# A change to a kernel

A Trainium2 kernel in raw Bass. Each change is traced through the code before it is run; then its result is given, and at the end why.

## The inputs

The reference program's inputs, by name, type and shape:

~~~text
x: float32 [3125, 128]
src: int32 [50000]
dst: int32 [50000]
edge_attr_32: float32 [50000, 32]
L0_gnn_W1: float32 [512, 128]
L0_gnn_b1: float32 [512]
L0_gnn_W2: float32 [128, 512]
L0_gnn_b2: float32 [128]
L1_gnn_epsilon: float32 [1]
L1_gnn_We: float32 [32, 128]
L1_gnn_be: float32 [128]
L1_gnn_W1: float32 [128, 128]
L1_gnn_b1: float32 [128]
L1_gnn_g1: float32 [128]
L1_gnn_beta1: float32 [128]
L1_gnn_W2: float32 [128, 128]
L1_gnn_b2: float32 [128]
L1_gnn_g2: float32 [128]
L1_gnn_beta2: float32 [128]
L2_gnn_W1: float32 [128, 128]
L2_gnn_b1: float32 [128]
L2_gnn_W2: float32 [128, 128]
L2_gnn_b2: float32 [128]
L3_gnn_Mw: float32 [3, 128, 256]
L3_gnn_Mb: float32 [3, 128]
L3_gnn_Uw: float32 [3, 128, 1664]
L3_gnn_Ub: float32 [3, 128]
L3_gnn_bn_g: float32 [3, 128]
L3_gnn_bn_b: float32 [3, 128]
L3_gnn_mix_w: float32 [3, 128, 128]
L3_gnn_mix_b: float32 [3, 128]
L3_gnn_ln_g: float32 [3, 128]
L3_gnn_ln_b: float32 [3, 128]
~~~

## The kernel

This version passes the check below. Parts that the changes do not touch are left out, as marked.

~~~python
from contextlib import ExitStack
import numpy as np
import concourse.bass as bass
from concourse import mybir
F32 = mybir.dt.float32
BF16 = mybir.dt.bfloat16
F16 = mybir.dt.float16
I32 = mybir.dt.int32
ALU = mybir.AluOpType
ACT = mybir.ActivationFunctionType
AX = mybir.AxisListType
RMAX = bass.bass_isa.ReduceOp.max
ds = bass.ds
P = 128
N = 3125
E = 50000
D = 128
NB = -(-N // P)
NP = NB * P
HID = 512
HC = HID // P
AE = 33
WD = 64
NW = NP // WD
# ... lines 25 to 30 stand in the diff
ROUND = 12582912.0
BN_EPS = 1e-5
CB = 512
NCB = -(-NP // CB)
LT = 768
LC = 512
TW = 3
TC = 4
EC = 9
ET = 3
EG = -(-(-(-E // P)) // EC)
NT = -(-(-(-E // P)) // ET)
EL = -(-E // P) - EC * (EG - 1)
ETURNS = [NB // 3, (EG - 2 - 3 * (NB // 3)) // 3]
assert EG - 2 == 3 * sum(ETURNS) and -(-E // P) <= TC * P
EP0 = 3 * EC
V_X3, V_LAYER = 18, 5
S_X3, S_LAYER = 6, 2
MM3 = 5 * NB + 7
# ... lines 50 to 81 left out
def gnn_kernel(nc, ins, out):
# ... lines 83 to 88 left out
    with ExitStack() as ctx:
        def sb(name, shape, dt):
            return ctx.enter_context(nc.sbuf_tensor(name, shape, dt))
        def sem(name):
            return ctx.enter_context(nc.semaphore(name))
# ... lines 94 to 103 left out
        deg = sb("deg", [P, NB], F32)
# ... lines 105 to 108 left out
        d_self = sb("d_self", [P, NB], F32)
        root = sb("root", [P, NB], F32)
        dinv = sb("dinv", [P, NB], F32)
        rdeg = sb("rdeg", [P, NB], F32)
        log4 = sb("log4", [P, NB], F32)
        inv4 = sb("inv4", [P, NB], F32)
        ones = sb("ones", [P, P], F32)
        end_idx = sb("end_idx", [P, NB], I32)
        end_f = sb("end_f", [P, NB], F32)
        some = sb("some", [P, NB], F32)
# ... lines 119 to 176 left out
        sums = sbb("sums", [P, NW], F32)
        most = sbb("most", [P, 2], F32)
# ... lines 179 to 192 left out
        cum = sbb("cum", [P, NB + 1], F32)
        bctx.close()
        hs = sb("hs", [P, NB, 6, D], BF16)
        slab = [sb(f"slab{i}", [P, NB * P], BF16) for i in range(3)]
        slab_rest = sb("slab_rest", [P, NB * P], BF16)
        agg = sb("agg", [P, NB, D], F32)
# ... lines 199 to 211 left out
        ends = hs[:].rearrange("p b s f -> p (b s f)").bitcast(F32)[:, 0:NB * 2 * D].rearrange(
            "p (b s f) -> p b s f", b=NB, s=2)
        own_max = hs[:].rearrange("p b s f -> p (b s f)").bitcast(F32)[:, NB * 2 * D:NB * 3 * D].rearrange(
# ... lines 215 to 253 left out
        s_part0 = sem("s_part0")
# ... lines 255 to 259 left out
        s_before = sem("s_before")
        s_most = sem("s_most")
# ... lines 262 to 290 left out
        s_mid = sem("s_mid")
        s_hs = sem("s_hs")
# ... lines 293 to 298 left out
        s_trc = sem("s_trc")
        s_mm = sem("s_mm")
        s_res = sem("s_res")
        s_xt = sem("s_xt")
        s_xc = sem("s_xc")
        s_gm = sem("s_gm")
        s_g = sem("s_g")
        s_mix_now = sem("s_mix_now")
        s_shifted = sem("s_shifted")
        s_mix_row = sem("s_mix_row")
        s_ones16 = sem("s_ones16")
        s_mixed = sem("s_mixed")
        s_leak = sem("s_leak")
        s_rstd = sem("s_rstd")
        s_leaked = sem("s_leaked")
        s_added = sem("s_added")
        s_norm = sem("s_norm")
        s_hid = sem("s_hid")
        s_hidr = sem("s_hidr")
# ... lines 318 to 323 stand in the diff
        s_merged = sem("s_merged")
        s_y = sem("s_y")
        s_e = sem("s_e")
        s_grp = sem("s_grp")
        s_bu = sem("s_bu")
        s_ab = sem("s_ab")
        s_a_out = sem("s_a_out")
        s_gat = [sem(f"s_gat{i}") for i in range(RING)]
        s_run = sem("s_run")
        s_idx = sem("s_idx")
        s_last_turned = sem("s_last_turned")
        s_carry_t = sem("s_carry_t")
        s_carry_back = sem("s_carry_back")
        s_carry = sem("s_carry")
        s_carry_mm = sem("s_carry_mm")
        s_own = sem("s_own")
        s_sel = sem("s_sel")
        s_sel_turned = sem("s_sel_turned")
        s_sel_copy = sem("s_sel_copy")
# ... lines 343 to 365 left out
        def bank(i):
            return psum[:, i * 512:(i + 1) * 512]
# ... lines 368 to 379 left out
        def beside_edges(eng, c, body, group, normal=None, unroll=False, opening=None):
            first, before = (3 * sum(ETURNS[0:c]), sum(ETURNS[0:c]))
            def turn(i, edges, past):
                for s in range(3):
# ... lines 384 to 387 left out
                    elif body is not None:
                        body(3 * i + s, s, i)
                    if edges:
                        group(3 * i + (first + s), s, i + before, EC)
# ... lines 392 to 401 left out
            if c == 1:
                group(EG - 2, 0, sum(ETURNS), EC)
                group(EG - 1, 1, sum(ETURNS), EL)
# ... lines 405 to 407 left out
                elif body is not None or normal is not None:
# ... lines 409 to 416 left out
        def _(sp):
# ... lines 418 to 433 left out
            def counts(c, n):
                sp.wait_ge(s_spmm, NB * c + 3)
                sp.sem_inc(s_past, 1)
# ... lines 437 to 465 left out
            sp.wait_ge(s_rows, V_X3)
            sp.dma_start(x3_dram, x[:]).then_inc(s_x3, 16)
            for l in range(LAYERS):
                for i in range(NG):
                    sp.wait_ge(s_g, NG * l + i + 1)
                    sp.dma_start(a_dram[GB * i * P:(GB * i + GB) * P, :].rearrange("(b p) f -> p b f", p=P),
                                 g[:, GB * i:GB * i + GB, :]).then_inc(s_a_out, 16)
# ... lines 473 to 481 left out
                sp.wait_ge(s_hs, 10 * l + 30)
                sp.dma_start(agg[:].rearrange("p b f -> p (b f)"), sel_dram).then_inc(s_sel_in, 16)
# ... lines 484 to 505 left out
            sp.wait_ge(s_rows, V_X3 + V_LAYER * LAYERS + 2)
# ... lines 507 to 513 left out
        def _(pool):
            pool.sem_inc(s_tile, TW)
            pool.sem_inc(s_count, 1)
            pool.sem_inc(s_part1, 2)
            pool.sem_inc(s_store0, 16)
            pool.sem_inc(s_store1, 16)
            pool.sem_inc(s_ef_mm, 3 * ET)
            pool.sem_inc(s_ef, ET)
            pool.sem_inc(s_erun, EP0)
            for slot in range(3):
                pool.sem_inc(s_eout[slot], 16)
            pool.sem_inc(s_rest_used, 1)
            pool.sem_inc(s_spmm, 3)
            pool.sem_inc(s_agg, 3)
            pool.sem_inc(s_ut, 2)
            pool.sem_inc(s_vtr, 1)
            pool.sem_inc(s_var, 4)
            pool.sem_inc(s_vturned, 1)
            pool.sem_inc(s_vmm, 1)
            pool.sem_inc(s_take, 3)
            pool.sem_inc(s_vu, 1)
            pool.sem_inc(s_grp, NG)
            for slot in range(RING):
                pool.sem_inc(s_st[slot], 16)
            pool.sem_inc(s_prime, 1)
            nc.gpsimd.memset(ones[:], 1.0).then_inc(s_node, 1)
# ... lines 540 to 552 left out
                                    base=1, pattern=[[-1, P]], channel_multiplier=1).then_inc(s_const, 1)
            nc.gpsimd.affine_select(out=corner[:], in_=identity[:], compare_op=ALU.not_equal, fill=1.0,
                                    base=1 - P, pattern=[[-P, P]], channel_multiplier=1).then_inc(s_const, 1)
            pool.wait_ge(s_const, 9)
            nc.gpsimd.affine_select(out=identity[:], in_=identity[:], compare_op=ALU.not_equal, fill=1.0,
                                    base=0, pattern=[[-1, P]], channel_multiplier=1).then_inc(s_const, 1)
            nc.gpsimd.memset(far_row[:, 0:D], FAR)
            nc.gpsimd.memset(far_row[:, D:2 * D], -FAR)
            nc.gpsimd.memset(eps[:, 0:1], BN_EPS)
            nc.gpsimd.memset(eps[:, 1:2], 1e-30)
            nc.gpsimd.iota(iota_p[:], [[1, P]], base=0, channel_multiplier=0,
                           allow_small_or_imprecise_dtypes=True)
            nc.gpsimd.memset(carry_t[:, 0, 0:1], -MARK)
            nc.gpsimd.memset(carry_t[:, 1, 0:1], MARK).then_inc(s_const, 1)
            pool.wait_ge(s_row_idx, 1)
            for b in range(NB):
                nc.gpsimd.indirect_dma_start(
                    row_dst[:, b, :], None, ins["in_dst_pt"],
                    bass.IndirectOffsetOnAxis(ap=row_idx[:, b:b + 1], axis=0)).then_inc(s_row_dst, 16)
# ... lines 572 to 577 stand in the diff
            pool.wait_ge(s_end_idx, 1)
            for b in range(NB):
                nc.gpsimd.indirect_dma_start(
                    edge_sum[:, b, :], None, sums_dram,
                    bass.IndirectOffsetOnAxis(ap=end_idx[:, b:b + 1], axis=0)).then_inc(s_eends, 16)
            for l in range(LAYERS):
                pool.wait_ge(s_a_out, 16 * NG * l + 16 * NG)
                def gather(first, k):
                    slot, n = k % RING, len(cols_of(k)) if isinstance(first, int) and first == 0 else Q
                    pool.wait_ge(s_const, N_CONST)
                    pool.wait_ge(s_idx, GT * l + first + (k + 1))
                    pool.sem_inc(s_past, 1)
                    for j in range(n):
                        nc.gpsimd.indirect_dma_start(
                            rows_g[:, slot, j, :], None, a_dram,
                            bass.IndirectOffsetOnAxis(ap=idx_now[:, slot, j:j + 1], axis=0)).then_inc(s_gat[slot], 16)
                for k in range(RING):
                    gather(0, k)
                with pool.Fori(0, TURNS) as turn:
# ... lines 597 to 604 left out
                for b in range(NB):
                    nc.gpsimd.indirect_dma_start(
                        ends[:, b, :, :].rearrange("p s f -> p (s f)"), None, scan_dram,
                        bass.IndirectOffsetOnAxis(ap=end_idx[:, b:b + 1], axis=0)).then_inc(s_ends[b // GB], 16)
                for j in range(NCB):
                    at = slice(4 * j, min(NB, 4 * j + 4))
                    pool.wait_ge(s_leaked, NCB * l + j + 1)
                    nc.gpsimd.tensor_tensor(agg[:, at, :], agg[:, at, :], x[:, at, :], ALU.add).then_inc(s_added, 1)
        @block.vector
        def _(dve):
            made = [0]
            def step(ins_):
                made[0] += 1
                ins_.then_inc(s_dve, 1)
                dve.wait_ge(s_dve, made[0])
# ... lines 620 to 623 left out
            V.memset(cum[:, 0:1], 0.0)
# ... lines 625 to 628 left out
            V.tensor_scalar(in_use[:], lane[:], float(NW), None, ALU.is_lt)
            dve.wait_ge(s_places, 1)
            V.tensor_scalar(upto[:], places[:, 0:P], lane[:, 0:1], None, ALU.is_ge)
# ... lines 632 to 634 left out
            step(V.tensor_reduce(bounds[:], passed[:], AX.X, ALU.add))
            step(V.tensor_tensor(steps[:], bounds[:, 1:2], bounds[:, 0:1], ALU.subtract))
# ... lines 637 to 646 left out
            step(V.tensor_tensor(since[:], until[:], steps[:], ALU.subtract))
            step(V.scalar_tensor_tensor(offset[:], since[:], float(TW), bounds[:, 0:1], ALU.mult, ALU.subtract))
            V.tensor_scalar(minus_offset[:], line_ones[:, 0:P], offset[:, 0:1], -1.0, ALU.mult, ALU.mult)
            step(V.tensor_scalar(chosen_f[:], turn_of[:], since[:, 0:1], None, ALU.is_ge))
# ... lines 651 to 666 left out
            for c in range(TC):
                last = V.tensor_scalar(pick[:, c, :], tile_at[:], lane[:, 0:1], float(c * P), ALU.subtract,
# ... lines 669 to 672 left out
            V.tensor_copy(ranges[:, 1:NW + 1], bank(1)[:, P:P + NW]).then_inc(s_ranges, 1)
            V.tensor_copy(last_now[:, 0:1], dst_pt[:, T - 1:T])
            step(V.tensor_scalar(last_now[:, 1:2], dst_pt[:, T - 1:T], -float(KEYS), None, ALU.add))
            dve.wait_ge(s_const, 5)
            for k in range(2):
                ins_ = V.tensor_scalar(row_below[:, k * KEYS:(k + 1) * KEYS], key_row[:], last_now[:, k:k + 1], None,
                                       ALU.is_ge)
            ins_.then_inc(s_row_below, 1)
            dve.wait_ge(s_ranges, 1)
            turns = dve.value_load(ranges[0:1, NW:NW + 1], min_val=1, max_val=LT // TW)
            dve.wait_ge(s_row_count, 1)
            step(V.tensor_scalar(row_f[:], bank(0)[:, 0:NB], float(P - 1), None, ALU.min))
            V.tensor_copy(row_idx[:], row_f[:]).then_inc(s_row_idx, 1)
            dve.wait_ge(s_tables, 1)
            with dve.Fori(0, turns) as i:
                for j in range(TW):
                    at = (TW * i + j).with_bounds(min_val=0, max_val=LT - 1)
                    dve.wait_ge(s_tile, TW * i + (j + 1))
                    V.tensor_scalar(onehot_lane[:, j, :], lane_row[:], lane_at[:, ds(at, 1)], None, ALU.is_equal)
                    V.tensor_scalar(onehot_key[:, j, :], key_row[:], key_at[:, ds(at, 1)], None,
                                    ALU.is_equal).then_inc(s_oh, 1)
# ... lines 694 to 699 stand in the diff
            step(V.tensor_copy(mask_pt[:], prev_pt[:]))
            V.tensor_tensor(mask_pt[:], dst_ptf[:], mask_pt[:], ALU.is_equal)
            step(V.tensor_tensor(last_f[:, 0, :], last_f[:, 0, :], last_f[:, 1, :], ALU.is_equal))
# ... lines 703 to 714 stand in the diff
            def flat(tile):
                return tile[:].rearrange("p b f -> p (b f)")
            groups_done = [0]
            def by_groups(op):
                for b in range(NB):
                    ins_ = op(b)
                    if b % GB == GB - 1:
                        ins_.then_inc(s_group, 1)
# ... lines 723 to 739 stand in the diff
                return tile[:, ds(b, 1), :].rearrange("p a f -> p (a f)")
            def edge_chain(e, slot, use, n):
                for j in range(n):
                    before = esum[:, slot, j - 1, :] if j else esum[:, (slot - 1) % 3, EC - 1, :]
                    if j % ET == 0:
                        dve.wait_ge(s_prime, 1)
                        dve.wait_ge(s_ef, ET * e + (ET + j // ET + 1))
                    dve.wait_ge(s_prime, 1)
                    dve.wait_ge(s_erun, EC * e + (EP0 + j))
                    V.scalar_tensor_tensor(esum[:, slot, j, :], before, same[:, ds(EC * e + j, 1)],
                                           esum[:, slot, j, :], ALU.mult, ALU.add).then_inc(s_erun, 1)
            def normal_rows(i, part, n=3):
                now = slice(3 * i, 3 * i + n)
                if part == 3:
                    dve.wait_ge(s_fin, 4 * (3 * i + n) + finished[0])
                    for k in range(n):
                        last = V.bn_aggr(row(mv, 3 * i + k), row(stats, 3 * i + k))
                    last.then_inc(s_ln_stats, 1)
                elif part == 0:
                    dve.wait_ge(s_ln_std, i + 1)
                    V.reciprocal(rstd[:, now], std[:, now]).then_inc(s_ln_rstd, 1)
                    dve.wait_ge(s_ln_rstd, i + 1)
                    for k in range(n):
                        last = V.tensor_scalar(row(x, 3 * i + k), row(agg, 3 * i + k), row(mv, 3 * i + k)[:, 0:1],
                                               rstd[:, ds(3 * i + k, 1)], ALU.subtract, ALU.mult)
                    last.then_inc(s_ln_x, 1)
                elif part == 1:
                    dve.wait_ge(s_ln_hi, i + 1)
                    V.tensor_tensor(agg[:, now, :], x[:, now, :], hs[:, now, 3, :], ALU.subtract).then_inc(s_ln_rest, 1)
                else:
                    dve.wait_ge(s_ln_mid, i + 1)
                    V.tensor_tensor(hs[:, now, 5, :], agg[:, now, :], hs[:, now, 4, :], ALU.subtract).then_inc(s_ln_lo, 1)
# ... lines 772 to 775 left out
            def gather_sums(c, *finish, behind=None, late=0):
                def take(b, slot, turn):
                    dve.wait_ge(s_spmm, NB * c + b + 4)
                    V.tensor_reduce(row(agg, b), bank(slot)[:, 0:3 * D].rearrange("p (s f) -> p f s", s=3),
                                    AX.X, ALU.add).then_inc(s_agg, 1)
                    dve.wait_ge(s_agg, NB * c + b + 4)
                    for j, next_step in enumerate(finish):
                        if j:
                            dve.wait_ge(s_fin, len(finish) * b + (finished[0] + j))
                        next_step(b, row(agg, b)).then_inc(s_fin, 1)
                if c == 0:
                    beside_edges(dve, c, take, edge_chain)
                elif c == 1:
# ... lines 789 to 805 left out
            def layer_norm(source, stds):
                if source is not None:
                    for b in range(NB):
                        last = V.bn_stats(stats[:, b, :], source[:, b, :])
                    step(last)
                for b in range(NB):
                    last = V.bn_aggr(mv[:, b, :], stats[:, b, :])
                last.then_inc(s_rows, 1)
                dve.wait_ge(s_std, stds)
                step(V.reciprocal(rstd[:], std[:]))
            def normalized(target, source):
                return lambda b: V.tensor_scalar(target[:, b, :], source[:, b, :], mv[:, b, 0:1], rstd[:, b:b + 1],
                                                 ALU.subtract, ALU.mult)
            def chunk_stats(source, i):
                return V.bn_stats(cstats[:, i, :], source[:, i * CB:min(N, (i + 1) * CB)])
            def batch_norm(gamma, beta, stds):
                V.bn_aggr(cmv[:], cstats[:].rearrange("p a b -> p (a b)")).then_inc(s_rows, 1)
                dve.wait_ge(s_std, stds)
                step(V.reciprocal(cscale[:], cstd[:]))
                step(V.tensor_tensor(cscale[:], cscale[:], gamma, ALU.mult))
                step(V.tensor_tensor(cshift[:], cmv[:, 0:1], cscale[:], ALU.mult))
                V.tensor_tensor(cshift[:], beta, cshift[:], ALU.subtract).then_inc(s_rows, 1)
            def results(base, n, take):
# ... lines 829 to 836 stand in the diff
            V.tensor_tensor(std[:], end_f[:], deg[:], ALU.subtract)
            step(V.tensor_scalar(end_f[:], end_f[:], float(EP), -1.0, ALU.min, ALU.add))
            step(V.tensor_scalar(pk[:], end_f[:], -float((T - 1) // 2), 1.0 / T, ALU.add, ALU.mult))
            step(V.tensor_scalar(pk[:], pk[:], ROUND, None, ALU.add))
            step(V.tensor_scalar(pk[:], pk[:], -ROUND, None, ALU.add))
            step(V.scalar_tensor_tensor(std[:], pk[:], float(T), std[:], ALU.mult, ALU.subtract))
            V.scalar_tensor_tensor(pk[:], std[:], 0.5, pk[:], ALU.is_ge, ALU.mult)
            step(V.tensor_scalar(end_f[:], end_f[:], -float(EP), None, ALU.add))
# ... lines 845 to 852 stand in the diff
            dve.wait_ge(s_store1, 16 * NB + 16)
            dve.wait_ge(s_zero_row, 16)
            V.tensor_scalar(same, mask_pt[:], -1.0, None, ALU.is_ge)
            V.tensor_scalar(same_turn[:], mask_turn[:, 0, :], -1.0, None, ALU.is_ge)
# ... lines 857 to 863 stand in the diff
            dve.sem_inc(s_sel, 1)
            dve.sem_inc(s_rows, 1)
# ... lines 866 to 872 stand in the diff
                        lambda b, rows: V.scalar_tensor_tensor(rows, rows, 0.0, row(x, b), ALU.max, ALU.add),
                        lambda b, rows: V.bn_stats(row(stats, b), rows))
            dve.sem_inc(s_rows, 2)
            dve.wait_ge(s_eends, 16 * NB)
            def result_of(base, r, take):
                dve.wait_ge(s_mm, base + (r + 1))
                take(r, bank(3 + r % 3)[:, P:2 * P]).then_inc(s_res, 1)
                dve.wait_ge(s_res, base + (r + 1))
            def first_hidden(b):
                r = b - 3
                if r >= 0:
                    result_of(NB, r, lambda r, ps: V.tensor_scalar(blk(ft, r), ps, cols[:, 0:1], None, ALU.add))
                    if r % (CB // P) == CB // P - 1 or r == NB - 1:
                        ins_ = chunk_stats(ft, r // (CB // P))
                        if r == NB - 1:
                            step(ins_)
            gather_sums(2, plus(edge_sum),
                        lambda b, rows: V.scalar_tensor_tensor(rows, row(x, b), one_eps[:, 0:1], rows,
                                                               ALU.mult, ALU.add),
                        behind=first_hidden, late=3)
            dve.sem_inc(s_rows, 1)
            batch_norm(cols[:, 1:2], cols[:, 2:3], 3)
            for i in range(NCB):
                c = slice(i * CB, min(NP, (i + 1) * CB))
# ... lines 897 to 903 left out
            for b in range(NB):
                dve.wait_ge(s_mm, 2 * NB + NCB + b + 1)
                V.tensor_tensor(agg[:, b, :], bank(4 + b % 2)[:, 0:D], x[:, b, :], ALU.add).then_inc(s_res, 1)
                dve.wait_ge(s_res, 2 * NB + NCB + b + 1)
                last = V.bn_stats(stats[:, b, :], agg[:, b, :])
            step(last)
            layer_norm(None, 5)
            by_groups(normalized(x, agg))
            split(2, x, 0)
            ahead = NB // 3 + 1
            def leaky_and_split(b):
# ... lines 915 to 920 left out
                if 0 <= r < NB:
                    dve.wait_ge(s_ln_hi, ahead + r + 1)
                    V.tensor_tensor(agg[:, r, :], g[:, r, :], hs[:, r, 3, :], ALU.subtract).then_inc(s_ln_rest, 1)
                r = b - 5
                if 0 <= r < NB:
                    dve.wait_ge(s_ln_mid, ahead + r + 1)
                    V.tensor_tensor(hs[:, r, 5, :], agg[:, r, :], hs[:, r, 4, :], ALU.subtract).then_inc(s_ln_lo, 1)
            gather_sums(3, plus(x), times(rdeg), behind=leaky_and_split, late=5)
            dve.wait_ge(s_ln_lo, ahead + NB)
            dve.sem_inc(s_r1, NG)
            dve.sem_inc(s_hs, NG)
            dve.sem_inc(s_rows, 2)
            def layer_out(b):
                r = b - 3
                if 0 <= r < NB:
                    result_of(4 * NB + NCB, r, lambda r, ps: V.tensor_tensor(agg[:, r, :], ps, rows3[:, 2, :], ALU.add))
                    step(V.tensor_tensor(agg[:, r, :], agg[:, r, :], x[:, r, :], ALU.add))
                    step(V.bn_stats(stats[:, r, :], agg[:, r, :]))
                    V.bn_aggr(mv[:, r, :], stats[:, r, :]).then_inc(s_ln_stats, 1)
                r = b - 4
                if 0 <= r < NB:
                    dve.wait_ge(s_ln_std, ahead + r + 1)
                    step(V.reciprocal(rstd[:, r:r + 1], std[:, r:r + 1]))
                    V.tensor_scalar(x[:, r, :], agg[:, r, :], mv[:, r, 0:1], rstd[:, r:r + 1], ALU.subtract,
# ... lines 945 to 947 left out
            dve.sem_inc(s_rows, 3)
            lrows, lcols = weights["L3_rows"], weights["L3_cols"]
            def take_g(l, i):
                dve.wait_ge(s_gm, NG * l + i + 1)
                at = 2048 + 1024 * (i % 2)
                V.tensor_copy(flat(g)[:, GB * D * i:GB * D * (i + 1)], psum[:, at:at + GB * D]).then_inc(s_g, 1)
# ... lines 954 to 965 left out
            for l in range(LAYERS):
# ... lines 967 to 972 left out
                V.tensor_copy(cstats[:, 0, 0:1], dinv[:, 0:1]).then_inc(s_rows, 1)
                V.tensor_tensor(ft[:], flat(g), flat(g), ALU.mult).then_inc(s_rows, 1)
                dve.wait_ge(s_rows, told(2))
                split(2 * l + 4, g, 0)
                split(2 * l + 5, ft[:].rearrange("p (b f) -> p b f", b=NB), 3)
                dve.wait_ge(s_lw, 16 * len(LATER) * l + 16 * len(LATER))
                dve.wait_ge(s_ab, NB * l + NB)
                def both_sums(b, odd):
                    n = NB * l + b
                    dve.wait_ge(s_spmm, n + (NB * 5 + 4))
                    for k in range(2):
                        last = V.tensor_reduce(var_tmp[:, k, :], bank(2 + 2 * odd + k)[:, 0:3 * D].rearrange(
                            "p (s f) -> p f s", s=3), AX.X, ALU.add)
                    last.then_inc(s_agg, 1)
                def variances(b):
# ... lines 988 to 997 left out
                    V.tensor_tensor(var_tmp[:, 3, :], var_tmp[:, 1, :], var_tmp[:, 2, :], ALU.subtract).then_inc(
# ... lines 999 to 1002 left out
                def take_part(b):
# ... lines 1004 to 1008 left out
                    V.scalar_tensor_tensor(u0, ps[:, D:2 * D], log4[:, ds(b, 1)], u0, ALU.mult, ALU.add).then_inc(
                        s_take, 1)
                    dve.wait_ge(s_take, 3 * n + 4)
                    V.scalar_tensor_tensor(u0, ps[:, 2 * D:3 * D], inv4[:, ds(b, 1)], u0, ALU.mult,
# ... lines 1013 to 1017 left out
                def columns(turn, k):
# ... lines 1019 to 1026 left out
                    for j in range(n):
# ... lines 1028 to 1039 left out
                        V.scalar_tensor_tensor(at[:, D:2 * D], before[:, D:2 * D], mark, rows,
                                               ALU.subtract, ALU.min).then_inc(s_run, 1)
# ... lines 1042 to 1072 left out
                def merge(i, part):
                    at = slice(GB * i, GB * i + GB)
                    if part == 0:
                        dve.wait_ge(s_own, PAIRS * l + min(PAIRS, (GB * i + GB + 1) // 2))
                        dve.wait_ge(s_ends[i], 16 * GB * l + 16 * GB)
                        V.tensor_tensor(ends[:, at, 0, :], ends[:, at, 0, :], own_max[:, at, :], ALU.max)
                    elif part == 1:
# ... lines 1080 to 1086 left out
                for i in range(PAIRS):
                    at = slice(2 * i, min(NB, 2 * i + 2))
# ... lines 1089 to 1095 left out
                for b in range(NB):
                    if b == GB:
                        take_part(NB - 1)
                        dve.wait_ge(s_vu, NB * l + (NB + 1))
                    if b % GB < 4 and b // GB + 1 < NG:
                        merge(b // GB + 1, b % GB)
# ... lines 1102 to 1105 left out
                    step(V.scalar_tensor_tensor(u, ps[:, D:2 * D], log4[:, b:b + 1], blk(ft2, b), ALU.mult, ALU.add))
                    step(V.scalar_tensor_tensor(u, ps[:, 2 * D:3 * D], inv4[:, b:b + 1], u, ALU.mult, ALU.add))
# ... lines 1108 to 1121 left out
                step(V.tensor_tensor(row_rest, row_sum, row_hi, ALU.subtract))
                step(V.tensor_copy(row_mid, row_rest))
                step(V.tensor_tensor(row_lo, row_rest, row_mid, ALU.subtract))
# ... lines 1125 to 1128 left out
                def stats_of(j):
                    dve.wait_ge(s_added, NCB * l + j + 1)
                    for b in range(4 * j, min(NB, 4 * j + 4)):
                        ins_ = V.bn_stats(stats[:, b, :], agg[:, b, :])
                    return ins_
                for j in range(NCB):
                    at = slice(4 * j, min(NB, 4 * j + 4))
                    rows, ps = agg[:, at, :], bank(j)[:, 0:(at.stop - at.start) * D].rearrange("p (b f) -> p b f", f=D)
# ... lines 1137 to 1143 left out
                last.then_inc(s_rows, 1)
                dve.wait_ge(s_std, S_LAYER * l + (S_X3 + 2))
                step(V.reciprocal(rstd[:], std[:]))
# ... lines 1147 to 1149 left out
                def on_group(k):
                    return lrows[:, k:k + 1, :].to_broadcast([P, GB, D])
                for i in range(NG + 3):
                    now, past = slice(GB * i, GB * i + GB), slice(GB * i - GB, GB * i)
                    if i < NG:
                        dve.wait_ge(s_norm, NG * l + i + 1)
                        scaled = told_by(V.tensor_tensor(agg[:, now, :], agg[:, now, :], on_group(3), ALU.mult))
                    if 1 <= i <= NG:
                        dve.wait_ge(s_e, NG * l + i)
                        V.scalar_tensor_tensor(x[:, past, :], g[:, past, :], -1.0, agg[:, past, :], ALU.add,
                                               ALU.max).then_inc(s_grp, 1)
                    if i < NG:
                        dve.wait_ge(s_dve, scaled)
                        shifted = told_by(V.tensor_tensor(agg[:, now, :], agg[:, now, :], on_group(4), ALU.add))
                    if i < NG:
                        dve.wait_ge(s_dve, shifted)
                        V.tensor_scalar(g[:, now, :], agg[:, now, :], 0.0, None, ALU.min).then_inc(s_y, 1)
# ... lines 1167 to 1170 left out
            step(V.tensor_tensor(flat(agg), flat(g), flat(x), ALU.add))
            layer_norm(agg, S_X3 + S_LAYER * LAYERS + 1)
            by_groups(normalized(x, agg))
        @block.scalar
        def _(act):
# ... lines 1176 to 1189 left out
            with act.Fori(0, NB) as b:
                for h in range(2):
# ... lines 1192 to 1197 left out
                    A.activation(half(part_now[0], h), now, ACT.Copy,
                                 accum_out=sums[:, ds(2 * b + h, 1)]).then_inc(s_part0, 1)
# ... lines 1200 to 1204 left out
                    if h == 0:
# ... lines 1206 to 1208 left out
                        for k in range(2):
                            last = A.activation(below[:, k, :], rows, ACT.Relu, bias=node[:, k, ds(b, 1)], scale=-1.0,
                                                accum_out=above[:, k, ds(b, 1)])
                        last.then_inc(s_count, 1)
                act.wait_ge(s_part0, 2 * b + 2)
# ... lines 1214 to 1216 left out
            def split(n, source, at, groups=None, between=None):
                for i in range(NG):
                    group = slice(GB * i, GB * i + GB)
                    if groups is not None:
                        act.wait_ge(s_group, groups + (i + 1))
                    A.copy(hs[:, group, at, :], source[:, group, :]).then_inc(s_hi, 1)
                    if between:
                        between()
                for i in range(NG):
                    group = slice(GB * i, GB * i + GB)
                    act.wait_ge(s_r1, NG * n + (i + 1))
                    A.copy(hs[:, group, at + 1, :], agg[:, group, :]).then_inc(s_mid, 1)
                    if between:
                        between()
# ... lines 1231 to 1233 left out
                    if b >= 2:
                        act.wait_ge(s_mm, mms + (b - 1))
                    A.copy(turned[:, b % 2, 0:width], bank(b % 2)[:, 0:width]).then_inc(s_trc, 1)
            def edge_features(e, slot, use, n):
                act.wait_ge(s_prime, 1)
                act.wait_ge(s_eout[slot], 16 * use + 16)
                act.wait_ge(s_prime, 1)
                act.wait_ge(s_erun, EC * e + (EP0 - 2 * EC + 1))
                for q in range(-(-n // ET)):
                    m = min(ET, n - ET * q)
                    act.wait_ge(s_prime, 1)
                    act.wait_ge(s_ef_mm, ET * e + (3 * ET + q + 1))
                    A.activation(esum[:, slot, ET * q:ET * q + m, :].rearrange("p j f -> p (j f)"),
                                 bank(5 + q)[:, 0:m * D], ACT.Relu).then_inc(s_ef, 1)
                act.wait_ge(s_prime, 1)
                act.wait_ge(s_erun, EC * e + (EP0 + n))
                act.dma_start(sums_dram[0:EP, :].rearrange("(p t) f -> p t f", p=P)[:, ds(EC * e, n), :],
                              esum[:, slot, 0:n, :]).then_inc(s_eout[slot], 16)
# ... lines 1252 to 1262 stand in the diff
            for i in range(NB + 1):
                if i < NB:
                    act.wait_ge(s_tr, i + 1)
                    if i >= 2:
                        act.wait_ge(s_hid, i - 1)
                    A.copy(turned[:, i % 2, 0:D], bank(i % 2)[:, 0:D]).then_inc(s_trc, 1)
                if i >= 1:
                    b = i - 1
                    act.wait_ge(s_hid, b + 1)
                    if b >= 2:
                        act.wait_ge(s_mm, b - 1)
                    for k in range(HC):
                        last = A.activation(hidden[:, b % 2, k, :], bank(2 + b % 2)[:, k * P:(k + 1) * P], ACT.Relu,
                                            bias=weights["L0_b1"][:, k:k + 1])
                    last.then_inc(s_hidr, 1)
            act.wait_ge(s_rows, 4)
            sel_groups = [0]
            def copy_sel():
                i = sel_groups[0]
                if i < NG:
                    act.wait_ge(s_sel_turned, i + 1)
                    at = 1024 * (i % 2)
                    A.copy(ft[:, GB * P * i:GB * P * (i + 1)], psum[:, at:at + GB * P]).then_inc(s_sel_copy, 1)
                sel_groups[0] += 1
            def normal_rows(i, part, n=3):
                now = ds(3 * i, n)
                if part == 0:
                    act.wait_ge(s_ln_stats, i + 1)
                    A.activation(std[:, now], mv[:, now, 1:2].rearrange("p b s -> p (b s)"), ACT.Sqrt,
                                 bias=eps[:, 0:1]).then_inc(s_ln_std, 1)
                    act.wait_ge(s_ln_x, i + 1)
                    A.copy(hs[:, now, 3, :], x[:, now, :]).then_inc(s_ln_hi, 1)
                elif part == 1:
                    act.wait_ge(s_ln_rest, i + 1)
                    A.copy(hs[:, now, 4, :], agg[:, now, :]).then_inc(s_ln_mid, 1)
            split(1, g, 0, between=copy_sel)
# ... lines 1299 to 1303 left out
            act.sem_inc(s_std, 1)
# ... lines 1305 to 1320 left out
            act.wait_ge(s_rows, 9)
            for i in range(7):
                c = slice(i * 512, min(NP, (i + 1) * 512))
                A.activation(ft[:, c], ft[:, c], ACT.Relu, bias=cshift[:, 0:1], scale=cscale[:, 0:1]).then_inc(s_z, 1)
            root_of(10, cstd[:], cmv[:, 1:2], 0)
            act.wait_ge(s_rows, 11)
            for b in range(NB):
                if b >= 2:
                    act.wait_ge(s_mm, 2 * NB + 7 + b - 1)
                A.activation(turned[:, b % 2, 0:D], ft2[:, b * P:(b + 1) * P], ACT.Relu, bias=cshift[:, 0:1],
                             scale=cscale[:, 0:1]).then_inc(s_trc, 1)
            root_of(12, std[:], mv[:, :, 1], 0)
            split(2, x, 0, groups=NG)
            ahead = NB // 3 + 1
            for i in range(NB + 3):
# ... lines 1336 to 1338 left out
                if 0 <= r < NB:
                    act.wait_ge(s_ln_x, ahead + r + 1)
                    A.copy(hs[:, r, 3, :], g[:, r, :]).then_inc(s_ln_hi, 1)
                r = i - 3
                if r >= 0:
                    act.wait_ge(s_ln_rest, ahead + r + 1)
                    A.copy(hs[:, r, 4, :], agg[:, r, :]).then_inc(s_ln_mid, 1)
            act.sem_inc(s_hi, NG)
            act.sem_inc(s_mid, NG)
            for i in range(NB + 2):
# ... lines 1349 to 1351 left out
                if r >= 0:
                    act.wait_ge(s_ln_stats, ahead + r + 1)
                    A.activation(std[:, r:r + 1], mv[:, r, 1:2], ACT.Sqrt, bias=eps[:, 0:1]).then_inc(s_ln_std, 1)
            act.sem_inc(s_std, 1)
            def copy_xt(l, i):
                act.wait_ge(s_xt, NG * l + i + 1)
                at = 1024 * (i % 2)
                A.copy(ft2[:, GB * P * i:GB * P * (i + 1)], psum[:, at:at + GB * P]).then_inc(s_xc, 1)
            for i in range(NG):
                copy_xt(0, i)
            for l in range(LAYERS):
# ... lines 1363 to 1374 left out
                act.wait_ge(s_rows, told(1))
                split(2 * l + 4, g, 0, between=take_bu)
                act.wait_ge(s_rows, told(2))
                split(2 * l + 5, ft[:].rearrange("p (b f) -> p b f", b=NB), 3, between=take_bu)
                assert taken[0] == NB
                def deviations(b):
# ... lines 1381 to 1383 left out
                    A.activation(std_now[:], var_now[:], ACT.Sqrt, bias=eps[:, 1:2]).then_inc(s_std_now, 1)
# ... lines 1385 to 1410 left out
                for j in range(NCB):
                    at = slice(4 * j, min(NB, 4 * j + 4))
                    act.wait_ge(s_mixed, NCB * l + j + 1)
                    A.mul(agg[:, at, :], bank(j)[:, 0:(at.stop - at.start) * D].rearrange("p (b f) -> p b f", f=D),
                          0.01).then_inc(s_leak, 1)
                root_of(told(5), std[:], mv[:, :, 1], 0)
                A.activation(cstd[:], ones[:, 0:1], ACT.Exp)
                act.wait_ge(s_rstd, l + 1)
                def normalize(i):
                    for b in range(GB * i, GB * i + GB):
                        last = A.activation(agg[:, b, :], agg[:, b, :], ACT.Identity, bias=minus_mean[:, b:b + 1],
# ... lines 1422 to 1425 left out
                for i in range(NG):
                    at = slice(GB * i, GB * i + GB)
# ... lines 1428 to 1437 left out
        def _(pe):
# ... lines 1439 to 1466 left out
            regs = [pe.alloc_register(f"start_{w}") for w in range(NW + 1)]
            pe.wait_ge(s_ranges, 1)
            for lo in range(0, NW + 1, 26):
                part = slice(lo, min(NW + 1, lo + 26))
# ... lines 1471 to 1482 left out
            def without_first_part(b, h):
                pe.wait_ge(s_prime, 1)
                pe.wait_ge(s_part0, 2 * b + h)
# ... lines 1486 to 1504 left out
            for w in range(NW):
                hi = start_of(w + 1)
                window(w // 2, w % 2, lo, hi, w == 0)
                lo = hi
            pe.wait_ge(s_part1, NW + 1)
            pe.wait_ge(s_cum, 1)
            T_.matmul(bank(0)[:, 0:NB], shift[:], cum[:, 1:NB + 1], start=True, stop=False)
            T_.matmul(bank(0)[:, 0:NB], corner[:], cum[:, 0:NB], start=False, stop=True).then_inc(s_before, 1)
            without_first_part(NB, 0)
            def sums(c, n):
                flag = pe.value_load(overflow[0:1, 0:1], min_val=0, max_val=1)
                def one(b, slot, turn, halves=None):
                    pe.wait_ge(s_slab[slot], 16 * (SLABS[slot] * c + turn) + 16)
                    pe.wait_ge(s_agg, NB * c + b + 1)
                    count_products(pe, [bank(slot)], [3 if c in (2, 4) else 0], slab[slot], range(NB - 1), flag, c, b,
                                   slot, halves)
                def first():
                    one(0, 0, 0, n)
                return one, first
            def count_products(pe, banks, ats, counts, ks, flag, c, b, slot=0, halves=None):
                for k in ks:
# ... lines 1526 to 1531 stand in the diff
                        T_.matmul(ps[:, 0:3 * D], counts[:, k * P:(k + 1) * P],
                                 hs[:, k, at:at + 3, :].rearrange("p s f -> p (s f)"), start=(k == 0), stop=False,
                                 skip_group_check=True)
                with pe.If(flag > 0):
                    pe.wait_ge(s_prime, 1)
                    pe.wait_ge(s_slab_rest, 16 * (NB * c + b) + 16)
                    for k in range(NB):
                        for ps, at in zip(banks, ats):
                            mm = T_.matmul(ps[:, 0:3 * D], slab_rest[:, k * P:(k + 1) * P],
                                          hs[:, k, at:at + 3, :].rearrange("p s f -> p (s f)"), start=False,
                                          stop=False, skip_group_check=True)
                    mm.then_inc(s_rest_used, 1)
                if c == 2:
                    pe.wait_ge(s_prime, 1)
                    pe.wait_ge(s_sel_now, b + 1)
                    T_.matmul(banks[0][:, 0:D], hidden[:, 0, slot, :], ecarry[:], start=False, stop=False,
                              skip_group_check=True)
                k = NB - 1
                for ps, at in zip(banks, ats):
                    mm = T_.matmul(ps[:, 0:3 * D], counts[:, k * P:(k + 1) * P],
                                  hs[:, k, at:at + 3, :].rearrange("p s f -> p (s f)"), start=False, stop=True,
# ... lines 1553 to 1562 left out
            def turn(b, source, trcs):
                if b >= 2:
                    pe.wait_ge(s_trc, trcs + (b - 1))
                T_.transpose(bank(b % 2)[:, 0:P], source[:, b, :], identity[:]).then_inc(s_tr, 1)
            def turned_products(source, trcs, ress, product):
                for i in range(NB + 1):
                    if i < NB and source is not None:
                        turn(i, source, trcs)
# ... lines 1571 to 1576 left out
            def with_products(c, one, first, trcs, ress, product):
                for b in range(NB + 2):
                    if b == 0 and first:
                        first()
                    elif b < NB:
                        one(b, b % 3, b // 3)
                    if 1 <= b <= NB:
# ... lines 1584 to 1587 left out
                        T_.transpose(bank(3 + r % 3)[:, 0:P], agg[:, r, :], identity[:]).then_inc(s_tr, 1)
# ... lines 1589 to 1594 left out
            pe.wait_ge(s_rows, 1)
            pe.wait_ge(s_w, 16 * (1 + len(ONCE)))
            pe.wait_ge(s_rows, 2)
            pe.wait_ge(s_we3, 16)
            one, first = sums(0, 0)
            beside_edges(pe, 0, one, edge_products, opening=first)
            pe.wait_ge(s_rows, 3)
            for i in range(NB + 2):
                if i < NB:
                    turn(i, agg, 0)
# ... lines 1605 to 1623 left out
            for i in range(NG):
                if i >= 2:
                    pe.wait_ge(s_sel_copy, i - 1)
                for j in range(GB):
                    at, b = 1024 * (i % 2) + j * P, GB * i + j
# ... lines 1629 to 1631 left out
            one, first = sums(1, 1)
# ... lines 1633 to 1641 left out
            with_products(2, sums(2, 0)[0], None, NB, NB,
                          lambda ps, t: T_.matmul(ps, weights["L1_W1"][:], t, start=True, stop=True,
                                                  skip_group_check=True))
            for i in range(7):
                c = slice(i * 512, min(NP, (i + 1) * 512))
# ... lines 1647 to 1651 left out
            pe.wait_ge(s_rows, 11)
            turned_products(None, 2 * NB, 2 * NB + 7, lambda ps, t: T_.transpose(ps[:, 0:P], t, identity[:]))
            with_products(3, *sums(3, 2), 3 * NB, 3 * NB + NCB, from_rows(weights["L2_W1"][:], D))
            with_products(4, *sums(4, 3), 4 * NB, 4 * NB + NCB, from_rows(weights["L2_W2"][:], D))
            for l in range(LAYERS):
# ... lines 1657 to 1660 left out
                def turn_x(i):
                    if l:
                        pe.wait_ge(s_grp, NG * l + (i + 1))
                    else:
                        pe.wait_ge(s_ln_x, NB // 3 + 1 + NB + GB * (i + 1))
# ... lines 1666 to 1669 left out
                    for j in range(GB):
                        at = 1024 * (i % 2) + j * P
                        mm = T_.transpose(psum[:, at:at + P], x[:, GB * i + j, :], identity[:])
                    mm.then_inc(s_xt, 1)
                def source_part(k):
# ... lines 1675 to 1677 left out
                    for j in range(GB):
                        at, b = 2048 + 1024 * (k % 2) + j * D, GB * k + j
# ... lines 1680 to 1695 left out
                pe.wait_ge(s_hs, 10 * l + 30)
# ... lines 1697 to 1733 left out
                for i in range(PAIRS):
                    if i >= 4:
                        pe.wait_ge(s_own, PAIRS * l + i - 3)
                    for j in range(min(2, NB - 2 * i)):
                        mm = T_.matmul(bank(2 + i % 4)[:, j * 2 * D:(j + 1) * 2 * D], agg[:, 2 * i + j, :], carry[:],
# ... lines 1739 to 1744 left out
                for i in range(NB + 2):
                    if i < NB:
                        if i % GB == 0:
                            pe.wait_ge(s_merged, NG * l + (i // GB + 1))
# ... lines 1749 to 1768 left out
                pe.wait_ge(s_rows, told(4))
# ... lines 1770 to 1802 left out
        at = attr.reshape(AE, P, T)[:, :, j::ET].transpose(0, 2, 1)
# ... lines 1804 to 1855 left out
~~~

## The check

Each version is built for the chip and then run in the instruction-level simulator with its race detector on. The run must end, and the outputs must be finite and agree with the reference within bounds. A version can fail by a data race, a semaphore race, a deadlock, NaN or inf, wrong values, a read of memory that it has not written, or a refusal by the build. The simulator fills memory that was never written with NaN and refuses most reads of bytes that still belong to an earlier tile.

## Change 1, to the kernel above

~~~diff
--- before.py
+++ after.py
@@ -25,6 +25,7 @@
 KEYS = NB * WD
 LAYERS = 3
 GB = 5
+LOW = 3
 NG = NB // GB
 FAR = -3.0e38
 MARK = 1.5e38
@@ -318,6 +319,8 @@
         s_rows = sem("s_rows")
         s_group = sem("s_group")
         s_std = sem("s_std")
+        s_low = sem("s_low")
+        s_log = sem("s_log")
         s_x3 = sem("s_x3")
         s_lm = sem("s_lm")
         s_lw = sem("s_lw")
@@ -572,6 +575,12 @@
             pool.wait_ge(s_most, 1)
             nc.gpsimd.partition_all_reduce(most[:, 1:2], most[:, 0:1], P, RMAX).then_inc(s_flag, 1)
             pool.wait_ge(s_flag, 2)
+            for n in range(2):
+                for i in range(LOW):
+                    group = slice(GB * i, GB * i + GB)
+                    pool.wait_ge(s_mid, NG * n + (i + 1))
+                    nc.gpsimd.tensor_tensor(hs[:, group, 2, :], agg[:, group, :], hs[:, group, 1, :],
+                                            ALU.subtract).then_inc(s_low, 1)
             for slot in range(3):
                 pool.wait_ge(s_eout[slot], 16 * (1 + len(range(slot, EG, 3))))
             pool.wait_ge(s_zero_row, 16)
@@ -694,6 +703,12 @@
             dve.wait_ge(s_count, NB + 1)
             step(V.tensor_tensor(count[:], above[:, 0, :], above[:, 1, :], ALU.subtract))
             V.scalar_tensor_tensor(cum[:, 1:NB + 1], row_f[:], float(T), count[:], ALU.mult, ALU.add).then_inc(s_cum, 1)
+            dve.wait_ge(s_before, 1)
+            step(V.tensor_tensor(deg[:], cum[:, 1:NB + 1], bank(0)[:, 0:NB], ALU.subtract))
+            step(V.tensor_scalar(d_self[:], deg[:], 1.0, None, ALU.add))
+            V.tensor_scalar(some[:], deg[:], 0.5, None, ALU.is_ge).then_inc(s_rows, 1)
+            dve.wait_ge(s_part0, NW)
+            V.tensor_reduce(most[:, 0:1], sums[:], AX.X, ALU.max).then_inc(s_most, 1)
             dve.wait_ge(s_last, 16)
             V.tensor_copy(last_f[:], last_rows[:])
             V.tensor_copy(dst_ptf[:], dst_pt[:])
@@ -703,12 +718,8 @@
             V.tensor_scalar(mask_pt[:], mask_pt[:], MARK, -MARK, ALU.mult, ALU.add)
             V.tensor_scalar(mask_turn[:, 0, :], last_f[:, 0, :], MARK, -MARK, ALU.mult, ALU.add)
             step(V.tensor_scalar(mask_turn[:, 1, :], last_f[:, 0, :], -MARK, MARK, ALU.mult, ALU.add))
-            dve.wait_ge(s_part0, NW)
-            V.tensor_reduce(most[:, 0:1], sums[:], AX.X, ALU.max).then_inc(s_most, 1)
             dve.wait_ge(s_flag, 1)
             V.tensor_scalar(overflow[:], most[:, 1:2], 256.0, None, ALU.is_ge).then_inc(s_flag, 1)
-            dve.wait_ge(s_before, 1)
-            step(V.tensor_tensor(deg[:], cum[:, 1:NB + 1], bank(0)[:, 0:NB], ALU.subtract))
             step(V.tensor_copy(end_f[:], cum[:, 1:NB + 1]))
             def blk(tile, b):
                 return tile[:, b, :] if len(tile.shape) == 3 else tile[:, b * P:(b + 1) * P]
@@ -723,17 +734,20 @@
                 groups_done[0] += NG
                 dve.wait_ge(s_group, groups_done[0])
                 dve.sem_inc(s_rows, 1)
-            def split(n, source, at):
+            def split(n, source, at, skipped=0):
                 for i in range(NG):
                     group = slice(GB * i, GB * i + GB)
                     dve.wait_ge(s_hi, NG * n + (i + 1))
                     V.tensor_tensor(agg[:, group, :], source[:, group, :], hs[:, group, at, :],
                                     ALU.subtract).then_inc(s_r1, 1)
-                for i in range(NG):
+                for i in range(skipped, NG):
                     group = slice(GB * i, GB * i + GB)
                     dve.wait_ge(s_mid, NG * n + (i + 1))
                     V.tensor_tensor(hs[:, group, at + 2, :], agg[:, group, :], hs[:, group, at + 1, :],
                                     ALU.subtract).then_inc(s_hs, 1)
+                if skipped:
+                    dve.wait_ge(s_low, skipped * n + skipped)
+                    dve.sem_inc(s_hs, skipped)
                 dve.wait_ge(s_hs, NG * n + NG)
             finished = [0]
             def row(tile, b):
@@ -829,8 +843,6 @@
                 for b in range(n):
                     dve.wait_ge(s_mm, base + (b + 1))
                     take(b, bank(4 + b % 2)).then_inc(s_res, 1)
-            step(V.tensor_scalar(d_self[:], deg[:], 1.0, None, ALU.add))
-            V.tensor_scalar(some[:], deg[:], 0.5, None, ALU.is_ge).then_inc(s_rows, 1)
             cols, rows3 = weights["L1_cols"], weights["rows"]
             dve.wait_ge(s_w, 16 * (1 + len(ONCE)))
             V.tensor_scalar(one_eps[:], cols[:, 6:7], 1.0, None, ALU.add)
@@ -845,8 +857,6 @@
             step(V.tensor_tensor(end_f[:], end_f[:], some[:], ALU.mult))
             V.tensor_scalar(end_idx[:], end_f[:], float(EP), None, ALU.add).then_inc(s_end_idx, 1)
             dve.wait_ge(s_std, 1)
-            step(V.tensor_scalar(log4[:], log4[:], 0.25, None, ALU.mult))
-            V.reciprocal(inv4[:], log4[:])
             V.reciprocal(rdeg[:], d_self[:])
             step(V.reciprocal(dinv[:], root[:]))
             dve.wait_ge(s_store0, 16 * NB + 16)
@@ -857,7 +867,10 @@
             V.memset(ecarry_t[:, 0:1], 0.0)
             step(V.memset(esum[:, 2, EC - 1, :], 0.0))
             by_groups(lambda b: V.tensor_scalar(g[:, b, :], x[:, b, :], dinv[:, b:b + 1], None, ALU.mult))
-            split(0, g, 0)
+            split(0, g, 0, skipped=LOW)
+            dve.wait_ge(s_log, 1)
+            step(V.tensor_scalar(log4[:], log4[:], 0.25, None, ALU.mult))
+            V.reciprocal(inv4[:], log4[:])
             gather_sums(0, plus(g), times(dinv),
                         lambda b, rows: V.tensor_scalar(ft2[:, ds(b * P, P)], iota_p[:], pk[:, ds(b, 1)], None,
                                                         ALU.is_equal))
@@ -866,7 +879,7 @@
             results(0, NB, lambda b, ps: V.tensor_scalar(g[:, b, :], ps[:, 0:D], dinv[:, b:b + 1], None, ALU.mult))
             dve.wait_ge(s_res, NB)
             dve.sem_inc(s_rows, 1)
-            split(1, g, 0)
+            split(1, g, 0, skipped=LOW)
             gather_sums(1, plus(g),
                         lambda b, rows: V.scalar_tensor_tensor(rows, rows, dinv[:, ds(b, 1)], rows3[:, 0, :],
                                                                ALU.mult, ALU.add),
@@ -1252,11 +1265,11 @@
             def root_of(rows, target, source, e):
                 act.wait_ge(s_rows, rows)
                 A.activation(target, source, ACT.Sqrt, bias=eps[:, e:e + 1]).then_inc(s_std, 1)
+            act.wait_ge(s_rows, 1)
+            A.activation(root[:], d_self[:], ACT.Sqrt).then_inc(s_std, 1)
+            A.activation(log4[:], d_self[:], ACT.Ln, bias=ones[:, 0:1]).then_inc(s_log, 1)
             act.wait_ge(s_flag, 2)
             act.dma_start(scan_dram[EP:EP + 1, :], far_row[:]).then_inc(s_far, 16)
-            act.wait_ge(s_rows, 1)
-            A.activation(log4[:], d_self[:], ACT.Ln, bias=ones[:, 0:1])
-            A.activation(root[:], d_self[:], ACT.Sqrt).then_inc(s_std, 1)
             split(0, g, 0, groups=0)
             beside_edges(act, 0, None, edge_features)
             cols = weights["L1_cols"]
@@ -1526,6 +1539,10 @@
                     if halves is not None and k % GB == 0:
                         if c == 4:
                             pe.wait_ge(s_ln_lo, NB // 3 + 1 + k + GB)
+                        elif c < 2 and k // GB < LOW:
+                            pe.wait_ge(s_low, LOW * halves + k // GB + 1)
+                        elif c < 2:
+                            pe.wait_ge(s_hs, NG * halves + k // GB - LOW + 1)
                         else:
                             pe.wait_ge(s_hs, NG * halves + k // GB + 1)
                     for ps, at in zip(banks, ats):
~~~

### Trace

1. The diff, hunk by hunk.
- `LOW = 3`, new constant. From the header NB = 25, GB = 5, NG = 5, NW = 50.
- Semaphores `s_low`, `s_log`.
- Pool: for n = 0, 1 and i = 0..2, wait `s_mid`, write `hs[:, group, 2, :]` from `agg` and `hs[..., 1, :]`, increment `s_low`.
- Vector: `deg`, `d_self`, `some` (with `s_rows`) and `most` move up; their old places are deleted.
- `split` gains `skipped`: the low loop runs over groups 3, 4, then a wait on `s_low` and `dve.sem_inc(s_hs, skipped)`.
- `log4` scaling and `inv4` move behind `split(0)`, guarded by `s_log`; splits 0 and 1 pass `skipped=LOW`.
- Scalar: `root` and `log4` move ahead of the `s_flag` wait.
- PE: for c < 2, groups 0..2 wait on `s_low`, and groups 3, 4 wait on `s_hs` at 1 and 2 above the base.

2. Pool subtraction: legal and fed? Operands `agg` (F32), `hs` (BF16) and the output are in SBUF; of the two on-chip memories, SBUF and PSUM, the Trainium skill bars GpSimd only from PSUM. `pool.wait_ge(s_mid, NG * n + (i + 1))` takes 1, 2, 3 and then 6, 7, 8. Each `s_mid` comes from the scalar copy of `agg` into `hs[:, group, at + 1, :]`, which itself waited for `s_r1`, the completion of the vector write of `agg`. Both inputs are therefore complete, and the output slot at + 2 = 2 is the right one.

3. Does the Pool block anything by sitting there? Its next waits are `s_eout`, `s_zero_row` and `s_end_idx`, then the `edge_sum` gathers, which the vector engine awaits only by `dve.wait_ge(s_eends, 16 * NB)`, after `gather_sums(1)`. The n = 1 trips need `s_mid` 6..8, from split 1, before `gather_sums(1)`. Split 1 needs product 0, and its first trip needs `s_low` 1..3, already produced. The issuer of `s_zero_row` is not printed, but the Pool itself waits for it right after the new loop. No cycle appears in the printed lines.

4. Moved `deg`: does it read `cum` too early? `cum` is written with `.then_inc(s_cum, 1)`, PE waits `s_cum` 1, runs two matmuls and increments `s_before`; the new `dve.wait_ge(s_before, 1)` follows. Both `cum` and bank 0 are ordered. `d_self` and `some` read `deg` after a `step`. PE reaches `s_before` through the windows and `s_part1`, neither of which is printed to need the masks that now come later.

5. `most`: `dve.wait_ge(s_part0, NW)` moved with it, so `sums` is complete. The Pool reduces after `s_most`, and `dve.wait_ge(s_flag, 1)` remains before `overflow`. `s_rows` 1 no longer implies `overflow`, yet PE also waits `s_rows` 2 before `sums(0, 0)`, and that increment comes after many completed vector steps behind `overflow`. This closes.

6. Scalar order: `act.wait_ge(s_rows, 1)` covers `d_self`. `ones` is the Pool's first memset; PE's `shift` product lies on the path to `s_rows` 1, but the lines building `shift` and its wait are left out. The vector engine waits `s_std` 1 for `root`, and `s_log` 1 for `log4`, whose scaling is a `step` before `inv4`. The far-row DMA still waits `s_flag` 2.

7. Count of `s_hs` over a split: two increments from groups 3, 4, plus 3 from `sem_inc`, gives 5; split 1 ends at 10; `10 * l + 30` is unaffected. `s_low` ends at 3, then 6. `dve.wait_ge(s_low, skipped * n + skipped)` waits 3 and 6, so the Pool's reads of `agg` finish before `gather_sums` rewrites it.

8. PE trips, c = 0 and halves = 0: k = 0, 5, 10 wait `s_low` 1, 2, 3; k = 15 waits `s_hs` 1; k = 20 waits `s_hs` 2. For c = 1: `s_low` 4, 5, 6 and `s_hs` 6, 7. Each intended value names the right group. Which increments can bring `s_hs` to 2, though?

9. The vector program for n = 0 reads: wait `s_mid` 4, subtract group 3 `.then_inc(s_hs, 1)`; wait `s_mid` 5, subtract group 4 `.then_inc(s_hs, 1)`; `dve.wait_ge(s_low, 3)`; `dve.sem_inc(s_hs, 3)`; and only then `dve.wait_ge(s_hs, 5)`.
The Trainium skill's PSUM page separates engine instructions, whose increments fire on completion, from sequencer-only semaphore operations, which wait only for earlier instructions to be dispatched. The `sem_inc` is of the second kind. The one wait before it is on the Pool's `s_low`, which depends on `s_mid` 1..3 and says nothing of the vector subtractions of groups 3, 4.

10. A schedule by hand: the Pool has reached `s_low` = 3 when `s_mid` 5 arrives. Group 3 is done, so `s_hs` = 1. Group 4 is dispatched and still writing `hs[:, 20:25, 2, :]`. The `s_low` wait passes at once, `sem_inc` makes `s_hs` 4, and PE's wait for 2 at k = 20 passes. PE may then read slot 2 of row 20 while it is being written. With group 3 also in flight, even the wait for 1 is met by the `sem_inc`. For split 1 the same holds: 6 or 7 can be met by 5 + 3.

11. Does another edge forbid it? PE at k = 20 has waited `s_low` 3 and `s_hs` 1, neither bound to group 4's completion. The closing `dve.wait_ge(s_hs, NG * n + NG)` stands after the increment. Elsewhere the kernel places a completion wait first: `dve.wait_ge(s_group, groups_done[0])` before `dve.sem_inc(s_rows, 1)`, and `dve.wait_ge(s_res, NB)` before a later one. In the unchanged `split` all five `s_hs` increments were attached to vector instructions, so a wait for i + 1 named one instruction.

12. Would timing hide it? The Pool's three subtractions are slower per element than the vector engine's, so `s_low` 3 may usually arrive after group 4 has landed, and values would then be right. That is a likelihood, and a race detector judges order.

13. Weighing: counts, moved reads, shapes and deadlock close on the printed lines. What stays open is the `s_hs` waits of 1 and 2 (6 and 7), which either the subtractions or the sequencer's increment of 3 can meet. The expected first failure is a semaphore race on `s_hs`, with the unordered read of `hs` slot 2 as its consequence. Doubt remains over whether the simulator lets a vector `sem_inc` overtake earlier vector instructions.

Verdict before the run: it fails with a semaphore race (chance of passing: 42 in 100).

### Result

The version failed with a semaphore race.

~~~text
SemaphoreRace: PE (I-16631) waits for semaphore $167 s_hs >= 1, which can be met by DVE (I-3024) (incremented it to 1) and also by DVE (I-3028) (incremented it to 5): on hardware the wait may pass after either.
~~~

## Trying a fix

Steps 9 to 11 found this fault. The PE's `s_hs >= 1` is meant for I-3024, group 3's subtraction; I-3028 is `dve.sem_inc(s_hs, skipped)`, reaching 2 + 3 = 5. That increment needs a completion wait on both subtractions, in the helper, thus for both splits.

~~~diff
--- before.py
+++ after.py
@@ -748,4 +748,5 @@
                 if skipped:
                     dve.wait_ge(s_low, skipped * n + skipped)
+                    dve.wait_ge(s_hs, NG * n + NG - skipped)
                     dve.sem_inc(s_hs, skipped)
                 dve.wait_ge(s_hs, NG * n + NG)
~~~

The new wait is for 2 in split 0 and 7 in split 1, counts that the two attached subtractions reach alone, so it cannot deadlock. The increment of 3 is then ordered after every increment that the PE's waits count, and the totals stay 5 and 10. The remaining risk is a fault hidden so far: `s_rows` 1 now comes before the mask work, and left-out lines may rely on its old place or on `s_flag` covering `ones`. Chance of passing: 80 in 100.

The patched version passed the check.

The pass bears out the cause: the waits for 2 and 7 put the increment of 3 behind both subtractions, which cures the fault (the patched version was not run on a chip). Nothing of the change is given up, since `dve.wait_ge(s_hs, NG * n + NG)` already held the vector engine until both had landed. The feared early `s_rows` 1 brought no failure in this check. The printed code shows no other place to mend.

## Why change 1 failed

An increment that a wait did not count is safe if it is ordered after that wait, or after the increments that the wait counted; this `sem_inc` was ordered after neither. The PSUM page of the Trainium skill gives the reason: engine increments fire on completion, sequencer ones need only earlier dispatch. Before the change, the vector subtractions of splits 0 and 1 made every count that the PE's waits for those splits name. By that page PE could read stale rows on a chip; that was not run.

The trace in hindsight. The forecast was right, and steps 8 to 10 decided it: intended values 1 and 2, an unguarded `sem_inc`, and the overtaking schedule. Recounted, `s_low` 3 and 6, `s_hs` 5 and 10, and the PE waits 1, 2 and 6, 7 all hold.

Step 12's "may usually arrive after group 4 has landed" is a timing guess that no run measured. Steps 3 and 6 rested partly on left-out lines (the issuer of `s_zero_row`, the building of `shift`); the patched version passes with those parts unchanged. Step 13's doubt, whether a vector `sem_inc` may overtake earlier vector instructions, is settled by the message for the checker: it counts both increments as able to meet the wait.

To carry over. When a change tops up a semaphore with a bulk `sem_inc` that other engines await at intermediate values, check for each such wait that the `sem_inc` is ordered after the increments that the wait is meant to count, or after the wait itself; a wait on a different semaphore that says nothing of either gives no such order.
